# Constant set-up split between the Pool and Vector engines in a raw, hand-synchronised adaLN cross-attention kernel

A Trainium2 kernel in raw Bass, reviewed for correctness before it was run.

## The reference

~~~python
import numpy as np
import jax
import jax.numpy as jnp
def _softmax(x, axis=-1):
    return jax.nn.softmax(x, axis=axis)
def _gelu(x):
    return jax.nn.gelu(x, approximate=True)
def _silu(x):
    return jax.nn.silu(x)
def _sigmoid(x):
    return jax.nn.sigmoid(x)
def _layernorm(x, axis=-1, eps=1e-05):
    m = jnp.mean(x, axis=axis, keepdims=True)
    v = jnp.var(x, axis=axis, keepdims=True)
    return (x - m) / jnp.sqrt(v + eps)
def _scatter_add(tgt, idx, src, axis=0):
    return tgt.at[idx].add(src)
def _segment_sum(src, seg, n):
    return jax.ops.segment_sum(src, seg, n)
kernel_name = 'mk_pixart_seq_d1_seqx_r2_deb1ea'
def setup_inputs(seed: int=0):
    np.random.seed(seed)
    _w = jnp.asarray
    def _rec_inputs():
        import jax
        import jax.numpy as jnp
        _rk = jax.random.key(seed)
        x = -0.0003929 + 0.9999 * jax.random.normal(jax.random.fold_in(_rk, 1), (16, 512, 512), jnp.float32)
        _lenS = 512 - jax.random.randint(jax.random.fold_in(_rk, 7), (16,), 0, max(1, 512 // 4) + 1, jnp.int32)
        _lenS2 = 120 - jax.random.randint(jax.random.fold_in(_rk, 8), (16,), 0, max(1, 120 // 4) + 1, jnp.int32)
        _ctx_1024P = jax.random.normal(jax.random.fold_in(_rk, 11), (16, 16, 512), jnp.float32)
        _ctx_1024c = jax.random.dirichlet(jax.random.fold_in(_rk, 511), 0.3 * jnp.ones((16,), jnp.float32), (16, 120))
        _ctx_1024t = jnp.einsum('bsk,bkd->bsd', _ctx_1024c, _ctx_1024P)
        _ctx_1024t = _ctx_1024t * jax.lax.rsqrt(jnp.mean(jnp.square(_ctx_1024t)) + 1e-12) * 0.953939
        ctx_1024 = -1.39393e-06 + 0.999914 * (_ctx_1024t + 0.3 * jax.random.normal(jax.random.fold_in(_rk, 611), (16, 120, 512), jnp.float32))
        cond_1024 = -0.00920427 + 1.00102 * jax.random.normal(jax.random.fold_in(_rk, 12), (16, 512), jnp.float32)
        return (x, ctx_1024, cond_1024)
    x, ctx_1024, cond_1024 = _rec_inputs()
    def _L0_xcond_setup():
        import jax, jax.numpy as jnp
        import numpy as np
        EPS = 1e-05
        def _ada_ln(x, c, W_ss, b_ss):
            mu = jnp.mean(x, axis=-1, keepdims=True)
            var = jnp.mean((x - mu) ** 2, axis=-1, keepdims=True)
            h = (x - mu) / jnp.sqrt(var + EPS)
            ss = jax.nn.silu(c) @ W_ss + b_ss
            scale, bias = jnp.split(ss, 2, axis=-1)
            return (1.0 + scale)[:, None, :] * h + bias[:, None, :]
        key = jax.random.key(seed)
        ks = jax.random.split(key, 12)
        B, Lq, Lkv, H = (8, 1024, 256, 512)
        s = 0.02
        return {'x_q': jax.random.normal(ks[0], (B, Lq, H), jnp.float32), 'x_kv': jax.random.normal(ks[1], (B, Lkv, H), jnp.float32), 't_vec': jax.random.normal(ks[2], (B, H), jnp.float32), 'Wq': jax.random.normal(ks[3], (H, H), jnp.float32) * s, 'bq': jnp.zeros((H,), jnp.float32), 'Wkv': jax.random.normal(ks[4], (H, 2 * H), jnp.float32) * s, 'bkv': jnp.zeros((2 * H,), jnp.float32), 'Wp': jax.random.normal(ks[5], (H, H), jnp.float32) * s, 'bp': jnp.zeros((H,), jnp.float32), 'Wss_q': jax.random.normal(ks[6], (H, 2 * H), jnp.float32) * s, 'bss_q': jnp.zeros((2 * H,), jnp.float32), 'Wss_kv': jax.random.normal(ks[7], (H, 2 * H), jnp.float32) * s, 'bss_kv': jnp.zeros((2 * H,), jnp.float32)}
    _L0_xcond_all = _L0_xcond_setup()
    _L0_xcond_in = {k: v for k, v in _L0_xcond_all.items() if k in ('Wq', 'bq', 'Wkv', 'bkv', 'Wp', 'bp', 'Wss_q', 'bss_q', 'Wss_kv', 'bss_kv')}
    del _L0_xcond_all
    return {'x': x, 'ctx_1024': ctx_1024, 'cond_1024': cond_1024, 'L0_xcond_Wq': _L0_xcond_in['Wq'], 'L0_xcond_bq': _L0_xcond_in['bq'], 'L0_xcond_Wkv': _L0_xcond_in['Wkv'], 'L0_xcond_bkv': _L0_xcond_in['bkv'], 'L0_xcond_Wp': _L0_xcond_in['Wp'], 'L0_xcond_bp': _L0_xcond_in['bp'], 'L0_xcond_Wss_q': _L0_xcond_in['Wss_q'], 'L0_xcond_bss_q': _L0_xcond_in['bss_q'], 'L0_xcond_Wss_kv': _L0_xcond_in['Wss_kv'], 'L0_xcond_bss_kv': _L0_xcond_in['bss_kv']}
def reference(x, ctx_1024, cond_1024, L0_xcond_Wq, L0_xcond_bq, L0_xcond_Wkv, L0_xcond_bkv, L0_xcond_Wp, L0_xcond_bp, L0_xcond_Wss_q, L0_xcond_bss_q, L0_xcond_Wss_kv, L0_xcond_bss_kv):
    import jax
    import jax.numpy as jnp
    def _L0_xcond_ref(x_q, x_kv, t_vec, Wq, bq, Wkv, bkv, Wp, bp, Wss_q, bss_q, Wss_kv, bss_kv):
        import jax, jax.numpy as jnp
        import numpy as np
        EPS = 1e-05
        def _ada_ln(x, c, W_ss, b_ss):
            mu = jnp.mean(x, axis=-1, keepdims=True)
            var = jnp.mean((x - mu) ** 2, axis=-1, keepdims=True)
            h = (x - mu) / jnp.sqrt(var + EPS)
            ss = jax.nn.silu(c) @ W_ss + b_ss
            scale, bias = jnp.split(ss, 2, axis=-1)
            return (1.0 + scale)[:, None, :] * h + bias[:, None, :]
        B, Lq, H = x_q.shape
        Lkv = x_kv.shape[1]
        nh = 16
        dh = H // nh
        xq = _ada_ln(x_q, t_vec, Wss_q, bss_q)
        xkv = _ada_ln(x_kv, t_vec, Wss_kv, bss_kv)
        q = (xq @ Wq + bq).reshape(B, Lq, nh, dh)
        kv = (xkv @ Wkv + bkv).reshape(B, Lkv, 2, nh, dh)
        k = kv[:, :, 0]
        v = kv[:, :, 1]
        scores = jnp.einsum('bqhd,bkhd->bhqk', q, k) / jnp.sqrt(jnp.float32(dh))
        attn = jax.nn.softmax(scores, axis=-1)
        out = jnp.einsum('bhqk,bkhd->bqhd', attn, v).reshape(B, Lq, H)
        return x_q + (out @ Wp + bp)
    x = _L0_xcond_ref(x, ctx_1024, cond_1024, L0_xcond_Wq, L0_xcond_bq, L0_xcond_Wkv, L0_xcond_bkv, L0_xcond_Wp, L0_xcond_bp, L0_xcond_Wss_q, L0_xcond_bss_q, L0_xcond_Wss_kv, L0_xcond_bss_kv)
    return x
_drawn_inputs = setup_inputs
def setup_inputs(seed=0):
    import zlib
    import numpy as np
    out = dict(_drawn_inputs(seed))
    spreads = {'L0_xcond_bq': (0.0, 2.0),
     'L0_xcond_bkv': (0.0, 0.1),
     'L0_xcond_bp': (0.0, 0.1),
     'L0_xcond_bss_q': (0.0, 0.8),
     'L0_xcond_bss_kv': (0.0, 0.341)}
    factors = {'L0_xcond_Wq': 6.512, 'L0_xcond_Wss_q': 8.0}
    for name, (base, spread) in spreads.items():
        noise = np.random.default_rng([zlib.crc32(name.encode()), seed]).standard_normal(out[name].shape)
        drawn = base * np.exp(spread * noise) if base else spread * noise
        out[name] = jnp.asarray(drawn.astype(out[name].dtype))
    for name, factor in factors.items():
        out[name] = (out[name] * factor).astype(out[name].dtype)
    return out
~~~

## The kernel before

This version failed with a data race:

~~~text
RaceCondition: Serialization hazard (Pool instruction with Q7 core 6 writing SBUF partitions 96-111 then Pool instruction with Q7 core 0 writing SBUF partitions 96-111): the earlier instruction is Pool instruction #9 and engine Pool is only synchronized with Pool instructions through #4 when the current instruction issues; two Q7 cores both reading, or both writing, the same 16 SBUF partitions at the same time can corrupt data and hang the Pool engine (seen on trn2 hardware). Make the Pool engine wait for the earlier instruction's completion before it issues the current one.
Earlier instruction:
I-1008 :  PL Memset out=[dt.float32@one_zero_set+4:[[8, 128], [1, 4]]] mode=Const constant=0 
Current instruction:
I-1009 :  PL Memset out=[dt.float32@kst_set+92160:[[960, 2], [1, 480]]] mode=Const constant=1065353216 
~~~

~~~python
import concourse.bass as bass
from concourse import mybir
from contextlib import ExitStack
def adaln_cross_attention_kernel(
    nc: bass.Bass,
    x: bass.AP,
    ctx_kv: bass.AP,
    cond: bass.AP,
    Wq: bass.AP,
    bq: bass.AP,
    Wkv: bass.AP,
    bkv: bass.AP,
    Wp: bass.AP,
    bp: bass.AP,
    Wss_q: bass.AP,
    bss_q: bass.AP,
    Wss_kv: bass.AP,
    bss_kv: bass.AP,
    out: bass.AP,
):
    f32, f32r = mybir.dt.float32, mybir.dt.float32r
    ALU, ACT, AX = mybir.AluOpType, mybir.ActivationFunctionType, mybir.AxisListType
    P = 128
    NB, L, D = x.shape
    KV = ctx_kv.shape[1]
    NH = 16
    DH = D // NH
    NC = D // P
    NT = L // P
    HG = P // DH
    EPS = 1e-5
    SCALE = float(DH) ** -0.5
    UNITS = NB * NC
    PAIR = 2 * NC
    GB = 4
    NG = NB // GB
    GN = GB * KV
    KS = 3 * DH + 2
    XT_AHEAD, OUT_BEHIND = 5, 5
    HI, LO = 0, 1
    PASSES = ((HI, HI), (HI, LO), (LO, HI))
    assert NC == NT == HG == 4 and 3 * DH == 96
    x_tiles = x.rearrange("b (t p) n -> (b t) p n", p=P)
    out_tiles = out.rearrange("b (t p) n -> (b t) p n", p=P)
    k_scratch = nc.dram_tensor("k_scratch", [2, NC, P, NB * KV], f32, kind="Internal").ap()
    v_scratch = nc.dram_tensor("v_scratch", [NB, KV, D], f32, kind="Internal").ap()
    ctx = ExitStack()
    with ctx:
        def sb(name, shape, dt=f32, where=ctx):
            return where.enter_context(nc.sbuf_tensor(name, shape, dt))
        def sem(name):
            return ctx.enter_context(nc.semaphore(name))
        with ExitStack() as early:
            wss = [sb("wss_kv", [P, NC, 2 * D], f32, early), sb("wss_q", [P, NC, 2 * D], f32, early)]
        xT = sb("xT", [P, 2, 2, NC, L], f32r)
        wq = sb("wq", [P, 2, NC, D], f32r)
        wp = sb("wp", [P, 2, NC, D], f32r)
        outT = sb("outT", [P, 2, 2 * NC, L], f32r)
        stack = sb("stack", [P, 2, HG, L], f32r)
        qT = sb("qT", [P, 2, 2, L], f32r)
        xin = sb("xin", [P, 2, NT, D])
        xres = sb("xres", [P, 4, D])
        h = sb("h", [P, NT, D])
        probs = sb("probs", [P, 2, HG, L])
        onorm = sb("onorm", [P, 2, L])
        rsum = sb("rsum", [P, L])
        xaff = sb("xaff", [P, 2, L])
        kst = sb("kst", [P, 2, HG, KV], f32r)
        kh = sb("kh", [P, 2, KV], f32r)
        kbd = sb("kbd", [P, 2, HG, KV], f32r)
        vt = sb("vt", [P, 2, D])
        bp_bc = sb("bp_bc", [P, D])
        bv_bc = sb("bv_bc", [P, D])
        ident = sb("ident", [P, P])
        ones = sb("ones", [P, DH])
        headmask = sb("headmask", [P, HG])
        minus_half = sb("minus_half", [P, 4])
        eps4 = sb("eps4", [P, 4])
        vecrows = sb("vecrows", [24, P])
        vecs = sb("vecs", [P, 24])
        crow = sb("crow", [NB, D])
        cexp = sb("cexp", [NB, D])
        csilu = sb("csilu", [NB, D])
        csT = sb("csT", [P, NC, NB])
        aff = [sb("aff_kv", [P, 2 * NC, NB]), sb("aff_q", [P, 2 * NC, NB])]
        one_zero = sb("one_zero", [P, 2 * NC])
        affb = sb("affb", [P, 2, 2 * NC])
        bst = sb("bst", [P, 4, 6])
        mv = sb("mv", [P, 2, 4, 2])
        rstd = sb("rstd", [P, 2, 4])
        mneg = sb("mneg", [P, NT, HG])
        mhl = sb("mhl", [P, NT, 2 * HG], f32r)
        mT = sb("mT", [2 * HG, 2, L], f32r)
        def wk(hl, k):
            return outT[:, hl, k, :]
        def wv(hl, k):
            return outT[:, hl, NC + k, :]
        def ctxT(hl, k):
            return stack[:, hl, k, 0:GN]
        hctx, cin = probs[0:KV, 0], probs[0:KV, 1]
        def f(ap):
            return ap.bitcast(f32)
        S = ctx.enter_context(nc.psum_tensor("S", [P, 4, 512], f32))
        pA = ctx.enter_context(nc.psum_tensor("pA", [P, 512], f32))
        pB = ctx.enter_context(nc.psum_tensor("pB", [P, 512], f32))
        pV = ctx.enter_context(nc.psum_tensor("pV", [P, 512], f32))
        pD = ctx.enter_context(nc.psum_tensor("pD", [P, 512], f32))
        KVB = (pA, pB, pV, pD)
        s_wss = [sem("s_wss_kv_in"), sem("s_wss_q_in")]
        s_cond, s_vecrows, s_bcast = sem("s_cond_in"), sem("s_vecrows_in"), sem("s_bcast_in")
        s_win = [sem(f"s_weight_in{n}") for n in range(4)]
        s_ctx = sem("s_ctx_in")
        s_const, s_ident0, s_ident = sem("s_const"), sem("s_ident0"), sem("s_ident")
        s_mask0 = sem("s_mask0")
        s_cexp, s_cden, s_crec, s_silu = sem("s_cexp"), sem("s_cden"), sem("s_crec"), sem("s_silu")
        s_early, s_earlyc = sem("s_early_transposed"), sem("s_early_copied")
        s_ss, s_ssb, s_aff = sem("s_ss"), sem("s_ss_biased"), sem("s_aff")
        s_whi, s_wlo = sem("s_weight_hi"), sem("s_weight_lo")
        s_cst, s_cag, s_cve, s_crs = sem("s_ctx_stats"), sem("s_ctx_aggr"), sem("s_ctx_vareps"), sem("s_ctx_rstd")
        s_hctx = sem("s_ctx_normalised")
        s_ct, s_ctm, s_ctb, s_cthi, s_ctlo = (sem("s_ctxT"), sem("s_ctxT_scaled"), sem("s_ctxT_biased"),
                                              sem("s_ctxT_hi"), sem("s_ctxT_lo"))
        s_kv, s_kvout, s_khi = sem("s_kv_product"), sem("s_kv_evacuated"), sem("s_k_hi")
        s_kst_out = [sem("s_k_stored0"), sem("s_k_stored1")]
        s_v_out = [sem("s_v_stored0"), sem("s_v_stored1")]
        s_x = [sem("s_x_in0"), sem("s_x_in1")]
        s_xres = [sem(f"s_xres_in{n}") for n in range(4)]
        s_store = [sem(f"s_y_stored{n}") for n in range(4)]
        s_kst = [sem("s_kst_in0"), sem("s_kst_in1")]
        s_kh = [sem("s_kh_in0"), sem("s_kh_in1")]
        s_v = [sem("s_v_in0"), sem("s_v_in1")]
        s_qst = [sem("s_qstack_in0"), sem("s_qstack_in1")]
        s_mst = [sem("s_mstack_in0"), sem("s_mstack_in1")]
        (u_qproj, u_qhi, u_qlo, u_kbd, u_smax, u_mneg, u_mhi, u_msplit, u_mt, u_mtc, u_st, u_exp, u_av, u_rsum,
         u_onorm, u_ohi, u_olo, u_out, u_resb, u_y, u_xt, u_xaff, u_xlo) = (sem("u_" + n) for n in (
            "qproj qhi qlo kbd smax mneg mhi msplit mt mtcopied st exp av rsum onorm outhi outlo out "
            "resbiased y xt xaff xlo").split())
        b_stats, b_aggr, b_vareps, b_rstd, b_h, b_aff = (sem("b_" + n) for n in
                                                         "stats aggr vareps rstd h aff".split())
        block = ctx.enter_context(nc.Block())
        class Step:
            def __init__(self, i, k):
                self.i, self.k = i, k
                self.static = isinstance(i, int)
            def has(self, d):
                return not self.static or 0 <= PAIR * self.i + self.k + d < UNITS
            def unit(self, d):
                return self.i * PAIR + (self.k + d)
            def batch(self, d):
                return self.i * 2 + (self.k + d) // NC
            def chunk(self, d):
                return (self.k + d) % NC
            def wait(self, eng, s, d, per=1, base=0):
                if not self.static:
                    eng.wait_ge(s, self.i * (PAIR * per) + ((self.k + d + 1) * per + base))
                    return
                n = min(PAIR * self.i + self.k + d + 1, UNITS)
                if n > 0:
                    eng.wait_ge(s, n * per + base)
            def wait_batch(self, eng, s, d, back=0):
                if not self.static:
                    eng.wait_ge(s, self.i * 2 + ((self.k + d) // NC + 1 - back))
                    return
                n = (PAIR * self.i + self.k + d) // NC + 1 - back
                if n > 0:
                    eng.wait_ge(s, n)
            def wait_units_of_batch(self, eng, s, d, back=0):
                if not self.static:
                    eng.wait_ge(s, self.i * PAIR + ((self.k + d) // NC + 1 - back) * NC)
                    return
                n = ((PAIR * self.i + self.k + d) // NC + 1 - back) * NC
                if n > 0:
                    eng.wait_ge(s, n)
            def wait_ring(self, eng, sems, d, dmas=1):
                m = len(sems)
                s = sems[(self.k + d) % m]
                if not self.static:
                    eng.wait_ge(s, self.i * (PAIR // m * 16 * dmas) + ((self.k + d) // m + 1) * 16 * dmas)
                    return
                n = (PAIR * self.i + self.k + d) // m + 1
                if n > 0:
                    eng.wait_ge(s, n * 16 * dmas)
            def wait_batch_dma(self, eng, sems, d):
                bk = (self.k + d) // NC
                if not self.static:
                    eng.wait_ge(sems[bk % 2], self.i * 16 + (bk // 2 + 1) * 16)
                    return
                eng.wait_ge(sems[bk % 2], ((2 * self.i + bk) // 2 + 1) * 16)
        def steps(eng, step):
            for k in range(-XT_AHEAD - 3, PAIR):
                step(Step(0, k))
            with eng.Fori(1, NB // 2 - 1) as i:
                for k in range(PAIR):
                    step(Step(i, k))
            for k in range(PAIR + OUT_BEHIND):
                step(Step(NB // 2 - 1, k))
        @block.sync
        def _(sp):
            sp.dma_start(crow[:, :], cond).then_inc(s_cond, 16)
            for row, src in ((0, bss_kv), (8, bss_q), (16, bq), (20, bkv[0:D])):
                n = src.shape[0] // P
                sp.dma_start(vecrows[row:row + n, :], src.rearrange("(a n) -> a n", n=P)).then_inc(s_vecrows, 16)
            sp.dma_start(wss[0][:, :, :], Wss_kv.rearrange("(k p) n -> p k n", p=P)).then_inc(s_wss[0], 16)
            sp.dma_start(cin, ctx_kv[0:GB].rearrange("b t n -> t b n")).then_inc(s_ctx, 16)
            weights = [Wkv[:, 0:D], Wkv[:, D:2 * D], Wq, Wp]
            for n in range(2):
                sp.dma_start(xin[:, n], weights[n].rearrange("(k p) n -> p k n", p=P)).then_inc(s_win[n], 16)
            sp.dma_start(wss[1][:, :, :], Wss_q.rearrange("(k p) n -> p k n", p=P)).then_inc(s_wss[1], 16)
            sp.dma_start(bp_bc[:, :], bp.rearrange("(a n) -> a n", a=1).broadcast_to([P, D])).then_inc(s_bcast, 16)
            sp.dma_start(bv_bc[:, :], bkv[D:2 * D].rearrange("(a n) -> a n", a=1).broadcast_to([P, D])).then_inc(s_bcast, 16)
            for n in range(2, 4):
                sp.wait_ge(s_whi, n - 1)
                sp.wait_ge(s_wlo, n - 1)
                sp.dma_start(xin[:, n - 2], weights[n].rearrange("(k p) n -> p k n", p=P)).then_inc(s_win[n], 16)
            def store_group(g):
                for c in range(NC):
                    sp.wait_ge(s_kvout, g * (NC + GB) + (c + 1))
                    for hl in (HI, LO):
                        sp.dma_start(k_scratch[hl, c, :, bass.ds(g * GN, GN)], f(qT[:, c % 2, hl, 0:GN]))\
                          .then_inc(s_kst_out[c % 2], 16)
                for b in range(GB):
                    sp.wait_ge(s_kvout, g * (NC + GB) + (NC + b + 1))
                    sp.dma_start(v_scratch[bass.ds(g * GB + b, 1)].rearrange("a t n -> (a t) n"), onorm[0:KV, b % 2, :])\
                      .then_inc(s_v_out[b % 2], 16)
            with sp.Fori(0, NG - 1) as g:
                sp.wait_ge(s_hctx, g + 1)
                sp.dma_start(cin, ctx_kv[bass.ds(g * GB + GB, GB)].rearrange("b t n -> t b n")).then_inc(s_ctx, 16)
                store_group(g)
            store_group(NG - 1)
            for par in range(2):
                sp.wait_ge(s_kst_out[par], 16 * 2 * NG * NC // 2)
                sp.wait_ge(s_v_out[par], 16 * NG * GB // 2)
            def step(t):
                d = XT_AHEAD + 3
                if t.chunk(d) == 0 and t.has(d):
                    if t.static and 2 * t.i + (t.k + d) // NC < 2:
                        sp.wait_ge(s_whi, 4)
                        sp.wait_ge(s_wlo, 4)
                    t.wait_batch(sp, b_h, d, back=2)
                    par = ((t.k + d) // NC) % 2
                    sp.dma_start(xin[:, par], x[bass.ds(t.batch(d), 1)].rearrange("a (t p) n -> p (a t) n", p=P))\
                      .then_inc(s_x[par], 16)
                if t.chunk(2) == 0 and t.has(2):
                    t.wait_units_of_batch(sp, u_av, 2, back=2)
                    par = ((t.k + 2) // NC) % 2
                    sp.dma_start(vt[0:KV, par, :], v_scratch[bass.ds(t.batch(2), 1)].rearrange("a t n -> (a t) n"))\
                      .then_inc(s_v[par], 16)
                if t.has(-3):
                    if not (t.static and t.i == 0 and t.k - 3 < 4):
                        t.wait_ring(sp, s_store, -7)
                    slot = (t.k - 3) % 4
                    sp.dma_start(xres[:, slot, :],
                                 x_tiles[bass.ds(t.unit(-3), 1)].rearrange("a p n -> (a p) n")).then_inc(s_xres[slot], 16)
                if t.has(2):
                    t.wait(sp, u_kbd, 0)
                    sp.dma_start(f(kh[:, t.k % 2, :]), k_scratch[HI, t.chunk(2), :, bass.ds(t.batch(2) * KV, KV)])\
                      .then_inc(s_kh[t.k % 2], 16)
                if t.has(1):
                    par = (t.k + 1) % 2
                    t.wait(sp, u_st, -1)
                    for s, hl in enumerate((HI, LO, HI)):
                        sp.dma_start(f(kst[DH * s:DH * (s + 1), par]),
                                     k_scratch[hl, t.chunk(1), :, bass.ds(t.batch(1) * KV, KV)]
                                     .rearrange("(j r) n -> r j n", r=DH)).then_inc(s_kst[par], 16)
                    t.wait(sp, u_qlo, 1)
                    for s, hl in enumerate((HI, HI, LO)):
                        for j in range(HG):
                            sp.dma_start(f(stack[DH * s:DH * (s + 1), par, j, :]),
                                         f(qT[DH * j:DH * (j + 1), par, hl, :])).then_inc(s_qst[par], 16)
                if t.has(0):
                    t.wait(sp, u_mtc, 0)
                    sp.dma_start(f(stack[3 * DH:KS, t.k % 2]), f(mT[:, t.k % 2, :]))\
                      .then_inc(s_mst[t.k % 2], 16)
                if t.has(-OUT_BEHIND):
                    t.wait(sp, u_y, -OUT_BEHIND)
                    slot = (t.k - OUT_BEHIND) % 4
                    sp.dma_start(out_tiles[bass.ds(t.unit(-OUT_BEHIND), 1)].rearrange("a p n -> (a p) n"),
                                 xres[:, slot, :]).then_inc(s_store[slot], 16)
            steps(sp, step)
            for s in s_store:
                sp.wait_ge(s, 16 * UNITS // 4)
        @block.gpsimd
        def _(pool):
            gp = nc.gpsimd
            gp.memset(ones[:, :], 1.0)
            gp.memset(minus_half[:, :], -0.5)
            gp.memset(eps4[:, :], EPS)
            gp.memset(one_zero[:, 0:NC], 1.0)
            gp.memset(one_zero[:, NC:2 * NC], 0.0)
            for par in range(2):
                gp.memset(f(kst[3 * DH:KS, par]), 1.0)
            gp.memset(ident[:, :], 0.0).then_inc(s_ident0, 1)
            gp.memset(headmask[:, :], 1.0).then_inc(s_mask0, 1)
            pool.wait_ge(s_ident0, 1)
            gp.affine_select(out=ident[:, :], in_=ident[:, :], compare_op=ALU.not_equal, fill=1.0, base=0,
                             pattern=[[-1, P]], channel_multiplier=1).then_inc(s_ident, 1)
            pool.wait_ge(s_mask0, 1)
            gp.affine_select(out=headmask[:, :], in_=headmask[:, :], compare_op=ALU.is_ge, fill=0.0, base=0,
                             pattern=[[-DH, HG]], channel_multiplier=1).then_inc(s_mask0, 1)
            pool.wait_ge(s_mask0, 2)
            gp.affine_select(out=headmask[:, :], in_=headmask[:, :], compare_op=ALU.is_ge, fill=0.0, base=DH - 1,
                             pattern=[[DH, HG]], channel_multiplier=-1).then_inc(s_const, 1)
            pool.wait_ge(s_ssb, 1)
            gp.tensor_scalar(aff[0][:, 0:NC, :], aff[0][:, 0:NC, :], 1.0, None, ALU.add).then_inc(s_aff, 1)
            pool.wait_ge(s_aff, 1)
            with pool.Fori(0, NG) as g:
                pool.wait_ge(s_cag, g + 1)
                gp.tensor_tensor(rstd[0:KV, 0, :], mv[0:KV, 0, :, 1], eps4[0:KV, :], ALU.add).then_inc(s_cve, 1)
                pool.wait_ge(s_cve, g + 1)
                gp.tensor_tensor(rstd[0:KV, 0, :], rstd[0:KV, 0, :], minus_half[0:KV, :], ALU.pow).then_inc(s_crs, 1)
                for k in range(NC):
                    pool.wait_ge(s_ctm, g * NC + (k + 1))
                    t3 = xaff[:, k % 2, 0:GN].rearrange("p (b t) -> p b t", b=GB)
                    bias = aff[0][:, NC + k, bass.ds(g * GB, GB)].rearrange("p (b a) -> p b a", a=1)\
                        .broadcast_to([P, GB, KV])
                    gp.tensor_tensor(t3, t3, bias, ALU.add).then_inc(s_ctb, 1)
                    pool.wait_ge(s_cthi, g * NC + (k + 1))
                    gp.tensor_tensor(ctxT(LO, k), xaff[:, k % 2, 0:GN], f(ctxT(HI, k)), ALU.subtract)\
                      .then_inc(s_ctlo, 1)
            pool.wait_ge(s_bcast, 32)
            def step(t):
                w = XT_AHEAD - 1
                if t.has(XT_AHEAD + 1) and t.chunk(XT_AHEAD + 1) == 0:
                    par = ((t.k + XT_AHEAD + 1) // NC) % 2
                    t.wait_batch(pool, b_aggr, XT_AHEAD + 1)
                    gp.tensor_tensor(rstd[:, par, :], mv[:, par, :, 1], eps4[:, :], ALU.add).then_inc(b_vareps, 1)
                    t.wait_batch(pool, b_vareps, XT_AHEAD + 1)
                    gp.tensor_tensor(rstd[:, par, :], rstd[:, par, :], minus_half[:, :], ALU.pow).then_inc(b_rstd, 1)
                if t.has(w):
                    par, k = ((t.k + w) // NC) % 2, t.chunk(w)
                    t.wait(pool, u_xaff, w)
                    gp.tensor_tensor(xT[:, LO, par, k, :], xaff[:, (t.k + w) % 2, :], f(xT[:, HI, par, k, :]),
                                     ALU.subtract).then_inc(u_xlo, 1)
                if t.has(1):
                    par = (t.k + 1) % 2
                    t.wait_ring(pool, s_kh, 1)
                    t.wait(pool, u_smax, -1)
                    gp.tensor_tensor(kbd[:, par],
                                     f(kh[:, par, :]).rearrange("p (a n) -> p a n", a=1).broadcast_to([P, HG, KV]),
                                     headmask[:, :].rearrange("p (j a) -> p j a", a=1).broadcast_to([P, HG, KV]),
                                     ALU.mult).then_inc(u_kbd, 1)
                if t.has(-2):
                    t.wait(pool, u_ohi, -2)
                    gp.tensor_tensor(outT[:, LO, (t.k - 2) % (2 * NC), :], onorm[:, t.k % 2, :],
                                     f(outT[:, HI, (t.k - 2) % (2 * NC), :]), ALU.subtract).then_inc(u_olo, 1)
                if t.has(-4):
                    slot = t.k % 4
                    t.wait_ring(pool, s_xres, -4)
                    gp.tensor_tensor(xres[:, slot, :], xres[:, slot, :], bp_bc[:, :], ALU.add).then_inc(u_resb, 1)
            steps(pool, step)
        @block.scalar
        def _(act):
            sc = nc.scalar
            act.wait_ge(s_cond, 16)
            sc.activation(cexp[:, :], crow[:, :], ACT.Exp, scale=-1.0).then_inc(s_cexp, 1)
            weights = [outT[:, HI, 0:NC], outT[:, HI, NC:2 * NC], wq[:, HI], wp[:, HI]]
            for n, hi in enumerate(weights):
                act.wait_ge(s_win[n], 16)
                sc.activation(hi, xin[:, n % 2], ACT.Copy).then_inc(s_whi, 1)
            with act.Fori(0, NG) as g:
                for k in range(NC):
                    act.wait_ge(s_ctb, g * NC + (k + 1))
                    act.wait_ge(s_kv, g * (NC + GB))
                    sc.activation(ctxT(HI, k), xaff[:, k % 2, 0:GN], ACT.Copy).then_inc(s_cthi, 1)
                for c in range(NC):
                    act.wait_ge(s_kv, g * (NC + GB) + (c + 1))
                    act.wait_ge(s_kst_out[c % 2], g * 64 + (c // 2) * 32)
                    sc.activation(qT[:, c % 2, HI, 0:GN], KVB[c][:, 0:GN], ACT.Identity, bias=vecs[:, 20 + c:21 + c])\
                      .then_inc(s_khi, 1)
            def step(t):
                if t.has(-2):
                    t.wait(act, u_onorm, -2)
                    t.wait_units_of_batch(act, u_out, -2, back=2)
                    sc.activation(outT[:, HI, (t.k - 2) % (2 * NC), :], onorm[:, t.k % 2, :], ACT.Copy)\
                      .then_inc(u_ohi, 1)
                if t.has(1):
                    par = (t.k + 1) % 2
                    t.wait(act, u_qproj, 1)
                    t.wait(act, u_smax, -1)
                    t.wait_ring(act, s_qst, -1, 3 * HG)
                    sc.activation(qT[:, par, HI, :], pA[:, :], ACT.Identity, bias=vecs[:, 16 + t.chunk(1):17 + t.chunk(1)])\
                      .then_inc(u_qhi, 1)
                if t.has(-1):
                    t.wait(act, u_st, -1)
                    t.wait(act, u_av, -3)
                    sc.activation(probs[0:KV, (t.k - 1) % 2], S[0:KV, :, :], ACT.Exp, scale=SCALE).then_inc(u_exp, 1)
                if t.has(0):
                    t.wait(act, u_mt, 0)
                    t.wait_ring(act, s_mst, -2)
                    sc.activation(mT[:, t.k % 2, :], pA[0:2 * HG, :], ACT.Copy).then_inc(u_mtc, 1)
                w = XT_AHEAD
                if t.has(w):
                    par, k = ((t.k + w) // NC) % 2, t.chunk(w)
                    t.wait(act, u_xt, w)
                    t.wait_batch(act, b_aff, w)
                    t.wait_units_of_batch(act, u_qproj, w, back=2)
                    t.wait(act, u_xlo, w - 2)
                    for dst in (xT[:, HI, par, k, :], xaff[:, (t.k + w) % 2, :]):
                        last = sc.activation(dst, pB[:, :], ACT.Identity, bias=affb[:, par, NC + k:NC + k + 1],
                                             scale=affb[:, par, k:k + 1])
                    last.then_inc(u_xaff, 1)
            steps(act, step)
        @block.vector
        def _(dve):
            ve = nc.vector
            dve.wait_ge(s_cexp, 1)
            ve.tensor_scalar(cexp[:, :], cexp[:, :], 1.0, None, ALU.add).then_inc(s_cden, 1)
            dve.wait_ge(s_cden, 1)
            ve.reciprocal(cexp[:, :], cexp[:, :]).then_inc(s_crec, 1)
            dve.wait_ge(s_crec, 1)
            ve.tensor_tensor(csilu[:, :], crow[:, :], cexp[:, :], ALU.mult).then_inc(s_silu, 1)
            dve.wait_ge(s_early, 1)
            ve.tensor_copy(csT[:, :, :], pA[:, 0:NC * NB].rearrange("p (k b) -> p k b", k=NC))
            ve.tensor_copy(vecs[:, :], pA[:, 256:256 + 24]).then_inc(s_earlyc, 1)
            lo = [outT[:, LO, 0:NC], outT[:, LO, NC:2 * NC], wq[:, LO], wp[:, LO]]
            hi = [outT[:, HI, 0:NC], outT[:, HI, NC:2 * NC], wq[:, HI], wp[:, HI]]
            def split_weight(n):
                dve.wait_ge(s_whi, n + 1)
                ve.tensor_tensor(lo[n], xin[:, n % 2], f(hi[n]), ALU.subtract).then_inc(s_wlo, 1)
            split_weight(0)
            split_weight(1)
            dve.wait_ge(s_earlyc, 1)
            for n in range(2):
                dve.wait_ge(s_ss, n + 1)
                ve.tensor_tensor(aff[n][:, :, :], (pB, pV)[n][:, 0:2 * NC * NB].rearrange("p (m b) -> p m b", b=NB),
                                 vecs[:, 8 * n:8 * n + 8].rearrange("p (m a) -> p m a", a=1)
                                 .broadcast_to([P, 2 * NC, NB]), ALU.add).then_inc(s_ssb, 1)
            split_weight(2)
            split_weight(3)
            dve.wait_ge(s_bcast, 32)
            def ctx_stats(g):
                dve.wait_ge(s_ctx, g * 16 + 16)
                for b in range(GB):
                    last = ve.bn_stats(bst[0:KV, b, :], cin[:, b, :])
                last.then_inc(s_cst, 1)
            def ctx_aggr():
                for b in range(GB):
                    last = ve.bn_aggr(mv[0:KV, 0, b, :], bst[0:KV, b, :])
                last.then_inc(s_cag, 1)
            def ctx_normalise(g):
                dve.wait_ge(s_crs, g + 1)
                if not (isinstance(g, int) and g == 0):
                    dve.wait_ge(s_ct, g * NC)
                for b in range(GB):
                    last = ve.tensor_scalar(hctx[:, b, :], cin[:, b, :], mv[0:KV, 0, b, 0:1], rstd[0:KV, 0, b:b + 1],
                                            ALU.subtract, ALU.mult)
                last.then_inc(s_hctx, 1)
            def ctx_scale(g):
                for k in range(NC):
                    dve.wait_ge(s_ct, g * NC + (k + 1))
                    if k >= 2:
                        dve.wait_ge(s_ctlo, g * NC + (k - 1))
                    scale = aff[0][:, k, bass.ds(g * GB, GB)].rearrange("p (b a) -> p b a", a=1)\
                        .broadcast_to([P, GB, KV])
                    ve.tensor_tensor(xaff[:, k % 2, 0:GN].rearrange("p (b t) -> p b t", b=GB),
                                     S[:, k, 0:GN].rearrange("p (b t) -> p b t", b=GB), scale, ALU.mult)\
                      .then_inc(s_ctm, 1)
            def k_lo(g):
                for c in range(NC):
                    dve.wait_ge(s_khi, g * NC + (c + 1))
                    ve.scalar_tensor_tensor(out=qT[:, c % 2, LO, 0:GN], in0=KVB[c][:, 0:GN],
                                            scalar=vecs[:, 20 + c:21 + c], in1=f(qT[:, c % 2, HI, 0:GN]),
                                            op0=ALU.add, op1=ALU.subtract).then_inc(s_kvout, 1)
            def v_out(g):
                for b in range(GB):
                    dve.wait_ge(s_kv, g * (NC + GB) + (NC + b + 1))
                    if not (isinstance(g, int) and g == 0 and b < 2):
                        dve.wait_ge(s_v_out[b % 2], g * 32 + (b // 2) * 16)
                    ve.tensor_tensor(onorm[0:KV, b % 2, :], KVB[b][0:KV, :], bv_bc[0:KV, :], ALU.add)\
                      .then_inc(s_kvout, 1)
            ctx_stats(0)
            dve.wait_ge(s_cst, 1)
            ctx_aggr()
            ctx_normalise(0)
            dve.wait_ge(s_aff, 1)
            with dve.Fori(0, NG - 1) as g:
                ctx_scale(g)
                ctx_stats(g + 1)
                dve.wait_ge(s_cst, g + 2)
                k_lo(g)
                ctx_aggr()
                ctx_normalise(g + 1)
                v_out(g)
            ctx_scale(NG - 1)
            k_lo(NG - 1)
            v_out(NG - 1)
            def step(t):
                if t.has(-2):
                    t.wait(dve, u_av, -2)
                    ve.reciprocal(rsum[:, :], pD[:, :]).then_inc(u_rsum, 1)
                    t.wait(dve, u_rsum, -2)
                    t.wait(dve, u_olo, -4)
                    ve.tensor_tensor(onorm[:, t.k % 2, :], pV[:, :], rsum[:, :], ALU.mult).then_inc(u_onorm, 1)
                if t.has(0):
                    t.wait(dve, u_smax, 0)
                    ve.tensor_reduce(out=mneg[:, :, :],
                                     in_=S[:, :, 0:HG * KV].rearrange("p t (j n) -> p t j n", j=HG),
                                     axis=AX.X, op=ALU.max, negate=True).then_inc(u_mneg, 1)
                    t.wait(dve, u_mneg, 0)
                    t.wait(dve, u_mt, -1)
                    ve.tensor_copy(mhl[:, :, 0:HG], mneg[:, :, :]).then_inc(u_mhi, 1)
                    t.wait(dve, u_mhi, 0)
                    ve.tensor_tensor(mhl[:, :, HG:2 * HG], mneg[:, :, :], f(mhl[:, :, 0:HG]), ALU.subtract)\
                      .then_inc(u_msplit, 1)
                if t.has(1):
                    par, c = (t.k + 1) % 2, t.chunk(1)
                    t.wait(dve, u_qhi, 1)
                    ve.scalar_tensor_tensor(out=qT[:, par, LO, :], in0=pA[:, :], scalar=vecs[:, 16 + c:17 + c],
                                            in1=f(qT[:, par, HI, :]), op0=ALU.add, op1=ALU.subtract)\
                      .then_inc(u_qlo, 1)
                d = XT_AHEAD
                if t.has(d) and t.chunk(d) == 0:
                    par = ((t.k + d) // NC) % 2
                    t.wait_batch(dve, b_rstd, d)
                    t.wait(dve, u_xt, d - 1)
                    for tt in range(NT):
                        last = ve.tensor_scalar(h[:, tt, :], xin[:, par, tt, :], mv[:, par, tt, 0:1],
                                                rstd[:, par, tt:tt + 1], ALU.subtract, ALU.mult)
                    last.then_inc(b_h, 1)
                d = XT_AHEAD + 1
                new_batch, par = t.has(d) and t.chunk(d) == 0, ((t.k + d) // NC) % 2
                if new_batch:
                    t.wait_batch_dma(dve, s_x, d)
                    for tt in range(NT):
                        last = ve.bn_stats(bst[:, tt, :], xin[:, par, tt, :])
                    last.then_inc(b_stats, 1)
                    t.wait_batch(dve, b_stats, d)
                    ve.tensor_tensor(affb[:, par, :], one_zero[:, :],
                                     aff[1][:, :, bass.ds(t.batch(d), 1)].rearrange("p c a -> p (c a)"), ALU.add)\
                      .then_inc(b_aff, 1)
                    for tt in range(NT):
                        last = ve.bn_aggr(mv[:, par, tt, :], bst[:, tt, :])
                    last.then_inc(b_aggr, 1)
                if t.has(-OUT_BEHIND):
                    slot = (t.k - OUT_BEHIND) % 4
                    t.wait(dve, u_out, -OUT_BEHIND)
                    t.wait(dve, u_resb, -OUT_BEHIND)
                    ve.tensor_tensor(xres[:, slot, :], pB[:, :], xres[:, slot, :], ALU.add).then_inc(u_y, 1)
            steps(dve, step)
        @block.tensor
        def _(pe):
            te = nc.tensor
            pe.wait_ge(s_ident, 1)
            pe.wait_ge(s_silu, 1)
            for k in range(NC):
                te.transpose(pA[:, k * NB:(k + 1) * NB], csilu[:, k * P:(k + 1) * P], ident[0:NB, 0:NB])
            pe.wait_ge(s_vecrows, 64)
            te.transpose(pA[:, 256:256 + 24], vecrows[:, :], ident[0:24, 0:24]).then_inc(s_early, 1)
            pe.wait_ge(s_earlyc, 1)
            for n in range(2):
                pe.wait_ge(s_wss[n], 16)
                for m in range(2 * NC):
                    for k in range(NC):
                        last = te.matmul((pB, pV)[n][:, m * NB:(m + 1) * NB], wss[n][:, k, m * P:(m + 1) * P],
                                         csT[:, k, :], start=(k == 0), stop=(k == NC - 1))
                last.then_inc(s_ss, 1)
            pe.wait_ge(s_ssb, 2)
            with pe.Fori(0, NG) as g:
                for k in range(NC):
                    if k == 0:
                        pe.wait_ge(s_hctx, g + 1)
                    pe.wait_ge(s_ctm, g * NC + k)
                    for b in range(GB):
                        last = te.transpose(S[:, k, b * KV:(b + 1) * KV], hctx[:, b, k * P:(k + 1) * P],
                                            ident[0:KV, 0:KV])
                    last.then_inc(s_ct, 1)
                pe.wait_ge(s_wlo, 2)
                for c in range(NC):
                    pe.wait_ge(s_kvout, g * (NC + GB))
                    n = 0
                    for k in range(NC):
                        if c == 0:
                            pe.wait_ge(s_ctlo, g * NC + (k + 1))
                        for wl, xl in PASSES:
                            last = te.matmul(KVB[c][:, 0:GN], wk(wl, k)[:, c * P:(c + 1) * P], ctxT(xl, k),
                                             start=(n == 0), stop=(n == 3 * NC - 1))
                            n += 1
                    last.then_inc(s_kv, 1)
                for b in range(GB):
                    pe.wait_ge(s_kvout, g * (NC + GB) + (b + 1))
                    n = 0
                    for k in range(NC):
                        for xl, wl in PASSES:
                            last = te.matmul(KVB[b][0:KV, :], ctxT(xl, k)[:, b * KV:(b + 1) * KV], wv(wl, k),
                                             start=(n == 0), stop=(n == 3 * NC - 1))
                            n += 1
                    last.then_inc(s_kv, 1)
            pe.wait_ge(s_wlo, 4)
            def step(t):
                if t.has(0):
                    par = t.k % 2
                    t.wait(pe, u_qhi, 0)
                    t.wait(pe, u_kbd, 0)
                    t.wait(pe, u_exp, -2)
                    for tt in range(NT):
                        last = te.matmul(S[:, tt, 0:HG * KV], qT[:, par, HI, tt * P:(tt + 1) * P],
                                         kbd[:, par].rearrange("p j n -> p (j n)"), start=True, stop=True)
                    last.then_inc(u_smax, 1)
                if t.has(1):
                    c, bpar = t.chunk(1), ((t.k + 1) // NC) % 2
                    if c == 0:
                        t.wait_units_of_batch(pe, u_xlo, 1)
                    t.wait(pe, u_mtc, -1)
                    if t.static and t.i == 0 and t.k == -1:
                        pe.wait_ge(s_kvout, NG * (NC + GB))
                    n = 0
                    for k in range(NC):
                        for wl, xl in PASSES:
                            last = te.matmul(pA[:, :], wq[:, wl, k, c * P:(c + 1) * P], xT[:, xl, bpar, k, :],
                                             start=(n == 0), stop=(n == 3 * NC - 1))
                            n += 1
                    last.then_inc(u_qproj, 1)
                if t.has(-1):
                    par = (t.k - 1) % 2
                    t.wait_ring(pe, s_kst, -1, 3)
                    t.wait_ring(pe, s_qst, -1, 3 * HG)
                    t.wait_ring(pe, s_mst, -1)
                    t.wait(pe, u_mneg, 0)
                    for j in range(HG):
                        last = te.matmul(S[0:KV, j, :], kst[0:KS, par, j, :], stack[0:KS, par, j, :],
                                         start=True, stop=True)
                    last.then_inc(u_st, 1)
                if t.has(-OUT_BEHIND):
                    tt, half = t.chunk(-OUT_BEHIND), ((t.k - OUT_BEHIND) // NC) % 2 * NC
                    if tt == 0:
                        t.wait_units_of_batch(pe, u_olo, -OUT_BEHIND)
                    t.wait(pe, u_xaff, XT_AHEAD - 1)
                    n = 0
                    for k in range(NC):
                        for xl, wl in PASSES:
                            last = te.matmul(pB[:, :], outT[:, xl, half + k, tt * P:(tt + 1) * P], wp[:, wl, k, :],
                                             start=(n == 0), stop=(n == 3 * NC - 1))
                            n += 1
                    last.then_inc(u_out, 1)
                if t.has(0):
                    t.wait(pe, u_msplit, 0)
                    t.wait(pe, u_qlo, 1)
                    for tt in range(NT):
                        last = te.transpose(pA[0:2 * HG, tt * P:(tt + 1) * P], f(mhl[:, tt, :]), ident[:, :])
                    last.then_inc(u_mt, 1)
                if t.has(-1):
                    par, bpar, c = (t.k - 1) % 2, ((t.k - 1) // NC) % 2, t.chunk(-1)
                    t.wait(pe, u_exp, -1)
                    t.wait_batch_dma(pe, s_v, -1)
                    t.wait(pe, u_onorm, -2)
                    for j in range(HG):
                        te.matmul(pV[DH * j:DH * (j + 1), :], vt[0:KV, bpar, (c * HG + j) * DH:(c * HG + j + 1) * DH],
                                  probs[0:KV, par, j, :], start=True, stop=True)
                    for j in range(HG):
                        last = te.matmul(pD[DH * j:DH * (j + 1), :], ones[0:KV, :], probs[0:KV, par, j, :],
                                         start=True, stop=True)
                    last.then_inc(u_av, 1)
                w = XT_AHEAD
                if t.has(w):
                    k = t.chunk(w)
                    if k == 0:
                        t.wait_batch(pe, b_h, w)
                    t.wait(pe, u_y, -OUT_BEHIND)
                    t.wait(pe, u_xaff, w - 1)
                    for tt in range(NT):
                        last = te.transpose(pB[:, tt * P:(tt + 1) * P], h[:, tt, k * P:(k + 1) * P], ident[:, :])
                    last.then_inc(u_xt, 1)
            steps(pe, step)
_INS = ["x", "ctx_1024", "cond_1024", "L0_xcond_Wq", "L0_xcond_bq", "L0_xcond_Wkv", "L0_xcond_bkv", "L0_xcond_Wp",
        "L0_xcond_bp", "L0_xcond_Wss_q", "L0_xcond_bss_q", "L0_xcond_Wss_kv", "L0_xcond_bss_kv"]
_OUT = ((16, 512, 512), "float32")
def kernel(**inputs):
    import numpy as _np
    import concourse.bacc as _bacc
    from concourse import mybir as _mybir
    from concourse.bass_utils import run_bass_kernel_spmd as _run
    nc = _bacc.Bacc("TRN2", target_bir_lowering=False, num_devices=1)
    arrays, args = {}, []
    for name in _INS:
        a = _np.ascontiguousarray(inputs[name])
        arrays[f"in_{name}_dram"] = a
        args.append(nc.dram_tensor(f"in_{name}_dram", a.shape, _mybir.dt.from_np(a.dtype), kind="ExternalInput").ap())
    shape, dtype = _OUT
    args.append(nc.dram_tensor("out_0_dram", shape, _mybir.dt.from_np(_np.dtype(dtype)), kind="ExternalOutput").ap())
    adaln_cross_attention_kernel(nc, *args)
    r = _run(nc, [arrays], core_ids=[0])
    return r.results[0]["out_0_dram"]
~~~

## The change

The change takes the plain constant fills (`ones`, `minus_half`, `eps4`, `one_zero` and the two all-ones rows of `kst`) off the Pool engine and issues them as Vector memsets, announced by a single `s_const` increment. The Pool engine keeps only the identity matrix and the head mask. Each of its set-up instructions now waits for the one before through `s_ident` and `s_mask`, so no two Q7 cores touch the same partitions at once. PE waits for the finished identity and for the constants before its first transpose, and the software-pipelined main loop is unchanged.

~~~diff
--- before.py
+++ after.py
@@ -109,10 +109,9 @@
         s_wss = [sem("s_wss_kv_in"), sem("s_wss_q_in")]
         s_cond, s_vecrows, s_bcast = sem("s_cond_in"), sem("s_vecrows_in"), sem("s_bcast_in")
         s_win = [sem(f"s_weight_in{n}") for n in range(4)]
         s_ctx = sem("s_ctx_in")
-        s_const, s_ident0, s_ident = sem("s_const"), sem("s_ident0"), sem("s_ident")
-        s_mask0 = sem("s_mask0")
+        s_const, s_ident, s_mask = sem("s_const"), sem("s_ident"), sem("s_mask")
         s_cexp, s_cden, s_crec, s_silu = sem("s_cexp"), sem("s_cden"), sem("s_crec"), sem("s_silu")
         s_early, s_earlyc = sem("s_early_transposed"), sem("s_early_copied")
         s_ss, s_ssb, s_aff = sem("s_ss"), sem("s_ss_biased"), sem("s_aff")
         s_whi, s_wlo = sem("s_weight_hi"), sem("s_weight_lo")
@@ -281,26 +280,22 @@
                 sp.wait_ge(s, 16 * UNITS // 4)
         @block.gpsimd
         def _(pool):
             gp = nc.gpsimd
-            gp.memset(ones[:, :], 1.0)
-            gp.memset(minus_half[:, :], -0.5)
-            gp.memset(eps4[:, :], EPS)
-            gp.memset(one_zero[:, 0:NC], 1.0)
-            gp.memset(one_zero[:, NC:2 * NC], 0.0)
-            for par in range(2):
-                gp.memset(f(kst[3 * DH:KS, par]), 1.0)
-            gp.memset(ident[:, :], 0.0).then_inc(s_ident0, 1)
-            gp.memset(headmask[:, :], 1.0).then_inc(s_mask0, 1)
-            pool.wait_ge(s_ident0, 1)
+            gp.memset(ident[:, :], 0.0).then_inc(s_ident, 1)
+            pool.wait_ge(s_ident, 1)
             gp.affine_select(out=ident[:, :], in_=ident[:, :], compare_op=ALU.not_equal, fill=1.0, base=0,
                              pattern=[[-1, P]], channel_multiplier=1).then_inc(s_ident, 1)
-            pool.wait_ge(s_mask0, 1)
+            pool.wait_ge(s_ident, 2)
+            gp.memset(headmask[:, :], 1.0).then_inc(s_mask, 1)
+            pool.wait_ge(s_mask, 1)
             gp.affine_select(out=headmask[:, :], in_=headmask[:, :], compare_op=ALU.is_ge, fill=0.0, base=0,
-                             pattern=[[-DH, HG]], channel_multiplier=1).then_inc(s_mask0, 1)
-            pool.wait_ge(s_mask0, 2)
+                             pattern=[[-DH, HG]], channel_multiplier=1).then_inc(s_mask, 1)
+            pool.wait_ge(s_mask, 2)
             gp.affine_select(out=headmask[:, :], in_=headmask[:, :], compare_op=ALU.is_ge, fill=0.0, base=DH - 1,
-                             pattern=[[DH, HG]], channel_multiplier=-1).then_inc(s_const, 1)
+                             pattern=[[DH, HG]], channel_multiplier=-1).then_inc(s_mask, 1)
+            pool.wait_ge(s_mask, 3)
+            pool.wait_ge(s_const, 1)
             pool.wait_ge(s_ssb, 1)
             gp.tensor_scalar(aff[0][:, 0:NC, :], aff[0][:, 0:NC, :], 1.0, None, ALU.add).then_inc(s_aff, 1)
             pool.wait_ge(s_aff, 1)
             with pool.Fori(0, NG) as g:
@@ -402,8 +397,15 @@
             steps(act, step)
         @block.vector
         def _(dve):
             ve = nc.vector
+            ve.memset(minus_half[:, :], -0.5)
+            ve.memset(eps4[:, :], EPS)
+            ve.memset(one_zero[:, 0:NC], 1.0)
+            ve.memset(one_zero[:, NC:2 * NC], 0.0)
+            for par in range(2):
+                ve.memset(f(kst[3 * DH:KS, par]), 1.0)
+            ve.memset(ones[:, :], 1.0).then_inc(s_const, 1)
             dve.wait_ge(s_cexp, 1)
             ve.tensor_scalar(cexp[:, :], cexp[:, :], 1.0, None, ALU.add).then_inc(s_cden, 1)
             dve.wait_ge(s_cden, 1)
             ve.reciprocal(cexp[:, :], cexp[:, :]).then_inc(s_crec, 1)
@@ -539,9 +541,10 @@
             steps(dve, step)
         @block.tensor
         def _(pe):
             te = nc.tensor
-            pe.wait_ge(s_ident, 1)
+            pe.wait_ge(s_ident, 2)
+            pe.wait_ge(s_const, 1)
             pe.wait_ge(s_silu, 1)
             for k in range(NC):
                 te.transpose(pA[:, k * NB:(k + 1) * NB], csilu[:, k * P:(k + 1) * P], ident[0:NB, 0:NB])
             pe.wait_ge(s_vecrows, 64)
~~~

## The check

The check is the build for the chip, then a run in the instruction-level simulator with its race detector on. The run must end, and the outputs must be finite and agree with the reference within bounds. The ways it can end:

A. it passes
B. a data race: two accesses to the same memory (SBUF, PSUM or DRAM) that nothing orders, a PSUM bank conflict among them
C. a semaphore race: a wait that different increments can meet, or an increment or clear that is not ordered with a wait and can change what the wait sees
D. deadlock or hang: instructions wait on each other for ever, whether the build finds the cycle, the simulator stops, or the run times out
E. NaN or inf turns up in an output or on the way
F. wrong values: finite, but they differ from the reference by more than the check allows
G. a read of memory that was never written or still holds another tile's data, or an access out of bounds
H. the build refuses the kernel: no space, an operand or instruction that the hardware rules do not allow, or a check of the builder such as low-precision accumulation
I. the chip stops the program with an error

## The review, before the run

**Changed lines**
- Pool hazard: the fill starting at partition 96 is gone from Pool. Every remaining Pool operand starts at partition 0, so each Q7 core keeps its own 16 partitions. Safe.
- `s_ident` reaches 2 and `s_mask` reaches 3, both from Pool alone, and each in-place `affine_select` waits for its input. Safe.
- `s_const` is incremented once, by the last Vector memset. Pool waits for it before reading `eps4` and `minus_half`; PE waits for it before `ones` and `kst[96:98]`. Vector's own read of `one_zero` is covered through PE and `dve.wait_ge(s_early, 1)`. Safe.
- The `kst` DMAs write partitions 0-95 and the memset writes 96-97, so they are disjoint. `wss` is overlaid by `xT` only (32 KiB each).

**Context phase**
- `s_kst_out` ends at 256 and `s_v_out` at 128 per parity, matching the waits.
- `xaff`, `ctxT`, `hctx`, `cin` and the KVB banks each have a wait before reuse. Cross-engine order for k=0,1 of the next group comes through `s_khi`.

**Main loop** (u = 8i+k, from -8 to 68)
- Ring semaphores hold one unit in flight per slot: `s_kst` 48, `s_qst` 192 and `s_mst` 16 per unit.
- `S`: smax(u) waits for exp(u-2), and st(u-1) waits for mneg(u). Safe.
- `pA`: mt(u) waits for `u_qlo` and qproj(u+1) waits for `u_mtc`. At u=0 there is no `u_mtc` wait, but PE at u=-1 waited for `b_h` ≥ 2, which Vector raises after qlo(0). Safe.
- `pV`/`pD`: av waits for `u_onorm`. Safe.
- Same-step waits form no cycle, so no deadlock was found.
- The algebra (hi/lo passes, max rows, head layout, biases) matches the reference.

**Least trusted: `pB` in the drain**

`pB` alternates between x-transposes and the output projection. Vector empties the projection with `ve.tensor_tensor(xres[:, slot, :], pB[:, :], ...).then_inc(u_y, 1)`. PE's only wait on that evacuation is `t.wait(pe, u_y, -OUT_BEHIND)`, and it sits inside `if t.has(w)` with w = 5. That block stops after u=58, since u+5 must stay below 64. The projection block runs on to u=68. Its own wait is `t.wait(pe, u_xaff, XT_AHEAD - 1)`, clamped to 64, so it is already satisfied from then on.

- u=60..63: out(u-5) is still protected by accident. st(u-1) waits for `u_mneg` of unit u, which Vector raises after y(u-6).
- u=64: the `u_mneg` wait clamps to 64, i.e. unit 63. Vector raises that in step 63 before y(58), which is last in that step. The `s_mst` DMA for unit 63 is issued before SP waits for y(58). Unit 59 has tt=3, so there is no `u_olo` wait. Nothing orders the Vector read of `pB` in y(58) before the matmul of out(59).
- u=65: tt=0 waits for `u_olo` ≥ 64, which follows onorm(63) and therefore y(59). Ordered.
- u=66, 67, 68: no wait blocks. After the last matmul of out(60) increments `u_out`, PE goes straight to out(61), whose first matmul has `start=True` on `pB`. Vector is only then reading `pB` for y(60). The same holds for units 62 and 63.

This is a PE write against a Vector read of one PSUM bank with no semaphore between them. In the last steps the two truly overlap in time. The Trainium skill's PSUM page says such an overlap is neither arbitrated nor stalled; it raises a collision error and the reader mostly gets wrong data. Here the race detector should report it first. The earlier version stopped in set-up, so its failure says nothing about this tail. A repair is an unconditional wait for y(u-6) in the projection block.

Chances: A 7%, B 84%, C 2%, D 2%, E 1%, F 2%, G 1%, H 1%, I 0%.

Forecast: B

## The result

The version failed with a data race.

~~~text
PsumBankConflict: PSUM bank conflict (core 0): PE WRITE(pB) and the earlier DVE READ(pB) both use PSUM bank 5, partitions 0-31, and nothing orders them: the earlier instruction is DVE instruction #761 and engine PE is only synchronized with DVE instructions through #760. Two engines may not access one 2048-byte PSUM bank within the same 32-partition quadrant at the same time, reads included and whether or not their bytes overlap (here partitions 0-127 on DVE and 0-127 on PE): the bank is one single-ported RAM per partition and the hardware does not arbitrate. On trn2 the NEFF runs to completion and NRT reports TRAINIUM_NC_ERROR_TYPE_PSUM_COLLISION (NRT_EXEC_COMPLETED_WITH_ERR, code 1004), a colliding read can return corrupted data and a colliding Activation or DVE write is mostly dropped; measured for every pairing of a PE write, an Activation read or write and a DVE read or write in one block, clean across quadrants and across banks. Order the two with a semaphore wait, or put them on different banks. (neuron-cc's scheduler fences such pairs, in a pass concourse does not run; Tile serializes the accesses to each PSUM bank.)
Prior Instruction I-2671 : DVE TensorTensor wait:S[u_resbiased]>=59 out=[dt.float32@xres_set+1024:[[2048, 128], [1, 512]]] in=[dt.float32@pB_set:[[512, 128], [1, 512]], dt.float32@xres_set+1024:[[2048, 128], [1, 512]]] op=AluOpType.add  update:S[u_y]++1
Current Instruction I-4480 :  PE Matmult wait:S[u_xaff]>=64 out=[dt.float32@pB_set:[[512, 128], [1, 512]]] in=[dt.float32r@wp_set:[[4096, 128], [1, 512]], dt.float32r@outT_set+384:[[8192, 128], [1, 128]]] start_tensor_calc=True stop_tensor_calc=False tile_size=(128, 128) tile_position=(0, 0) 
~~~

## The repair

A later version passed the same check. Against the failing version:

~~~diff
--- before.py
+++ after.py
@@ -628,6 +628,8 @@
                     if tt == 0:
                         t.wait_units_of_batch(pe, u_olo, -OUT_BEHIND)
                     t.wait(pe, u_xaff, XT_AHEAD - 1)
+                    if not t.has(XT_AHEAD - 1):
+                        t.wait(pe, u_y, -OUT_BEHIND - 1)
                     n = 0
                     for k in range(NC):
                         for xl, wl in PASSES:
@@ -638,6 +640,8 @@
                 if t.has(0):
                     t.wait(pe, u_msplit, 0)
                     t.wait(pe, u_qlo, 1)
+                    if not t.has(1):
+                        t.wait(pe, u_mtc, -1)
                     for tt in range(NT):
                         last = te.transpose(pA[0:2 * HG, tt * P:(tt + 1) * P], f(mhl[:, tt, :]), ident[:, :])
                     last.then_inc(u_mt, 1)
~~~

## Which parts matter

Each of these was run through the same check:

- only the part of the repair at lines 631 to 631 (from `n = 0`) of the failing version: passed the check
- only the part of the repair at lines 641 to 641 (from `for tt in range(NT):`) of the failing version: failed with a data race, as before

## Why

**The fault.** `pB` is one PSUM bank that PE fills for two purposes in the main loop. The output projection `te.matmul(pB[:, :], outT[...], wp[...])` is emptied by Vector, and the x-transposes are emptied by ScalarE. Vector reports that it has read the projection with `ve.tensor_tensor(xres[:, slot, :], pB[:, :], xres[:, slot, :], ALU.add).then_inc(u_y, 1)`.

PE's only wait on that report is `t.wait(pe, u_y, -OUT_BEHIND)`, inside the transpose block under `if t.has(w):` with `w = XT_AHEAD`, which is 5. Let u = 8·i + k. There are 64 units, so this block last runs at u = 58, where it waits for `u_y` ≥ 54. The projection block runs on to u = 68. Its own wait, `t.wait(pe, u_xaff, XT_AHEAD - 1)`, stands at 64 from u = 59 on. It has nothing to do with Vector's read.

**The reported pair.** The Vector instruction waits for `u_resbiased` ≥ 59, so it is y(58), issued in step 63. Its offset 1024 in `xres` is slot 2, which is 58 mod 4. The PE instruction reads `outT_set+384`, which is tt = 3, so it is the first matmul of out(59), in step 64.

In step 63 Vector has no unit 64 to split and no new batch. The instruction just before y(58) is therefore the one that raises `u_msplit` for unit 63. PE waits for that one in step 63, through `t.wait(pe, u_msplit, 0)`. This fits the message: PE is synchronised through #760, and y(58) is #761.

In step 64 PE passes these waits:
- `u_mneg` is clamped to 64, and Vector raised it before y(58).
- The DMA rings of unit 63 were issued before SP waits for y(58).
- `u_olo` is not waited for, because tt is 3.

So nothing orders the read before the write.

**Why not earlier or everywhere.** At u = 60 to 63, the score matmuls wait for `u_mneg` of unit u before the projection, and Vector raises that after y(u-6). At u = 65, tt is 0, and `u_olo` ≥ 64 follows y(59). At u = 66, 67 and 68 there is again no covering wait. The run stopped at its first report, so these later pairs are read from the code and were not shown by the run.

**The repair.** `if not t.has(XT_AHEAD - 1):` holds in this block from u = 60. There `t.wait(pe, u_y, -OUT_BEHIND - 1)` waits for `u_y` ≥ u - 5, which is y(u-6), the last reader of `pB`. The projection of u = 59 is covered by the wait at u = 58. The semaphore is raised by the reading instruction itself, so this is a cure. This part alone passed the check.

The second part, `t.wait(pe, u_mtc, -1)` before the `pA` transposes, acts only at u = 63. Alone, it left the check failing with a data race as before. It has nothing to do with this fault. The code already orders that reuse: in step 63, st(62) waits for `s_mst` of unit 62, and SP issues that DMA only after `u_mtc` of unit 62.

**Relation to the change.** The diff touches only set-up. The same `pB` lines stand in the version before, which stopped on a Pool hazard among the set-up memsets.

## On a chip

It would probably do harm on a chip. The Trainium skill's PSUM page says that a TensorE write and a VectorE read of one bank and quadrant at the same time are not arbitrated, raise `PSUM_COLLISION`, and mostly give the reader wrong data. By the code, the pair the tool named is probably apart in time, because st(63) first waits for a DMA; from u = 66 to 68 PE starts the next projection at once while Vector begins its read, so output rows of the last batch would be at risk (not run).

## The review in hindsight

The forecast was right, in letter and in place. The deciding step was to compare the range of steps of the guard with that of its resource: the `u_y` wait "sits inside `if t.has(w)` with w = 5. That block stops after u=58", while the projection goes on to u = 68. The review then tried each step from u = 60 for an indirect order and found u = 64 open. It named y(58) against out(59), which is the pair the tool reported. It also saw that u = 60 to 63 and u = 65 are covered only by other waits.

There is a real gap. For `pA` it wrote that "mt(u) waits for `u_qlo` and qproj(u+1) waits for `u_mtc`", and it examined only the start of the pipeline, u = 0. The same end effect exists there: at u = 63 no qproj(64) is issued, so that `u_mtc` wait is missing. The place is safe, because the `s_mst` ring of unit 62 orders it, but the review did not say so. The proposed unconditional wait is close to the repair that passed; that form itself was not run.

## What to carry to other kernels

In a software pipeline with guarded stages, list for each shared PSUM bank the waits that protect its reuse, and check which guard each wait sits under. When the stage that holds the wait runs out before the stage that needs it, the drain loses that protection, and a wait clamped to a value already waited for orders nothing new. Walk the drain step by step, since some steps may be covered by unrelated waits and their neighbours not. A failure during set-up says nothing about the steps behind it, so read the whole kernel again after the first error is removed.
